# A change to a kernel

A Trainium2 kernel in raw Bass. Each change is traced through the code before it is run; then its result is given, and at the end why.

## The inputs

From the reference program:

~~~python
kernel_name = 'mk_adj_ffn_d1_adj_r2_523c96'
~~~

The reference program's inputs, by name, type and shape:

~~~text
x: float32 [4096, 512]
adj: float32 [4096, 4096]
L0_gnn_key: float32 [4096, 512]
L0_gnn_value: float32 [4096, 512]
L0_gnn_Wq: float32 [512, 512]
L0_gnn_bq: float32 [512]
L0_gnn_Wk: float32 [512, 512]
L0_gnn_bk: float32 [512]
L0_gnn_Wv: float32 [512, 512]
L0_gnn_bv: float32 [512]
L0_gnn_Wm: float32 [512, 512]
L0_gnn_bm: float32 [512]
L0_ffn_Wg: float32 [512, 8]
L0_ffn_bg: float32 [8]
L0_ffn_We: float32 [8, 512, 512]
L0_ffn_be: float32 [8, 512]
~~~

## The kernel

This version passes the check below. Parts that the changes do not touch are left out, as marked.

~~~python
from contextlib import ExitStack
import concourse.bass as bass
from concourse import mybir
F32 = mybir.dt.float32
F16 = mybir.dt.float16
U32 = mybir.dt.uint32
ALU = mybir.AluOpType
ACT = mybir.ActivationFunctionType
AX_X = mybir.AxisListType.X
P = 128
NEG = -1e9
THRESHOLD = 1e-5
EPS = 1e-5
WS = 16.0
def graph_attention_moe_kernel(nc, x, adj, keyT, valueT, Wq, bq, Wk, bk, Wv, bv, WmT, bm, Wg, bg, WeT, be, outs):
    N, D = x.shape
    E = WeT.shape[0]
    KC = D // P
    T = N // P
    GT = D // P
# ... lines 21 to 23 left out
    C = N // CW
    MT = CW // P
    HALVES = len(outs)
    TH = T // HALVES
    NH = N // HALVES
    REGION = TH + 1
    DUMMY = E * REGION
# ... lines 31 to 35 left out
    TOKS = 16
    ROW = D + 2
    RING = 16
    YB = 4
    BEHIND = 3
# ... lines 41 to 43 left out
    TABLE_STEPS = 25
    assert TOKS % RING == 0 and len(OF_HALF) == SEQ and LEAD + PAIRS == BLOCKS and (T % HALVES) == 0
    PIECES = 4
    WP = D // 2
    assert E * 2 == TH and E == C and CW == D
# ... lines 49 to 55 stand in the diff
            return ctx.enter_context(nc.sbuf_tensor(name, shape, dt))
        def sem(name):
            return ctx.enter_context(nc.semaphore(name))
        key_region = sb("key_region", [P, 2 * KC * N], F16)
        val_region = sb("val_region", [P, 2 * T * D], F16)
        work = sb("work", [P, WORK], F32)
# ... lines 62 to 65 left out
        raw = val_region[:, 0:8 * KC * D].bitcast(F32).rearrange("p (w k d) -> p w k d", w=4, k=KC)
        wq_raw, wk_raw, wv_raw, wmT_raw = (raw[:, i] for i in range(4))
        w_split = val_region[:, 8 * KC * D:16 * KC * D].rearrange("p (w h k d) -> p w h k d", w=4, h=2, k=KC)
        wq, wk, wv, wmT = (w_split[:, i] for i in range(4))
        taken = [0]
        def carve(words):
            at = taken[0]
            taken[0] += words
            assert taken[0] <= WORK, taken
            return work[:, at:at + words]
        foldA = carve(KC * D).bitcast(F16).rearrange("p (h k d) -> p h k d", h=2, k=KC)
        foldV = carve(KC * D).bitcast(F16).rearrange("p (h k d) -> p h k d", h=2, k=KC)
        key_in = carve(KC * GW).rearrange("p (k n) -> p k n", k=KC)
        val_in = carve(KC * GW).rearrange("p (k n) -> p k n", k=KC)
        x_in = carve(GT * D).rearrange("p (t d) -> p t d", t=GT)
        vT = carve(KC * GW).bitcast(F16).rearrange("p (h k n) -> p h k n", h=2, k=KC)
        xnT = carve(KC * GW).bitcast(F16).rearrange("p (h k n) -> p h k n", h=2, k=KC)
        r_junk = carve(D)
        q_out = carve(KC * GW).bitcast(F16).rearrange("p (t h k n) -> p t h k n", t=GT, h=2, k=KC)
        g_row = carve(D)
# ... lines 86 to 89 left out
        taken[0] = 0
        w = carve(N)
        p_split = carve(N).bitcast(F16).rearrange("p (c h n) -> p c (h n)", c=C, h=2)
        adj_in = carve(ADJ * CW).rearrange("p (c n) -> p c n", c=ADJ)
        pT = carve(PTR * MT * P).bitcast(F16).rearrange("p (b f n) -> p b f n", b=PTR, f=2 * MT)
        s_adj = carve(2 * CW).rearrange("p (b n) -> p b n", b=2)
        prob = carve(2 * CW).rearrange("p (b n) -> p b n", b=2)
        q_in = carve(KC * P).bitcast(F16).rearrange("p (h k n) -> p h k n", h=2, k=KC)
        row_split = carve(D).bitcast(F16)
        row_hi_part, row_lo_part = row_split[:, 0:D], row_split[:, D:2 * D]
        ynT = carve(KC * P).bitcast(F16).rearrange("p (f n) -> p f n", f=2 * KC)
# ... lines 101 to 109 stand in the diff
        k_real = q1_words[0:1, BLOCKS * E:BLOCKS * E + BLOCKS]
        is_spare = q1_words[0:1, BLOCKS * E + BLOCKS:BLOCKS * E + 2 * BLOCKS]
        later = q1_words[:, 0:P]
        passed = q1_words[:, P:P + 2 * E].rearrange("p (i e) -> p i e", i=2)
        assert BLOCKS * (E + 2) <= KC * P
        taken[0] = 0
        be_all = carve(E * D).rearrange("p (e d) -> p e d", e=E)
        tokT = carve(YB * KC * P).bitcast(F16).rearrange("p (b h k n) -> p b h k n", b=YB, h=2, k=KC)
        y_tmp = carve(2 * D).rearrange("p (b d) -> p b d", b=2)
        assert taken[0] <= 12288
        moe_words = val_region[:, :].bitcast(F32)
        y_out = moe_words[:, 0:RING * D].rearrange("p (b d) -> p b d", b=RING)
        tok_in = [work[:, at:at + ROW] for at in range(12288, 12288 + YB * ROW, ROW)]
        tok_in += [moe_words[:, at:at + ROW] for at in range(RING * D, RING * D + (TOKS - YB) * ROW, ROW)]
        row_last = moe_words[:, RING * D + (TOKS - YB) * ROW:RING * D + (TOKS - YB + 1) * ROW]
        assert len(tok_in) == TOKS and 12288 + YB * ROW <= 14848
        ident = sb("ident", [P, P], F32)
        ones = sb("ones", [P, P], F32)
        neg_half = sb("neg_half", [P, GT], F32)
        c_row = sb("c_row", [P, D], F32)
# ... lines 130 to 142 left out
        moments = sb("moments", [P, GT, 2], F32)
        var_eps = sb("var_eps", [P, GT], F32)
        rstd = sb("rstd", [P, GT], F32)
# ... lines 146 to 164 left out
        picked = sb("picked", [P, E], F16)
        tri = sb("tri", [P, P], F32)
        tri_half = sb("tri_half", [P, P], F16)
        ones_half = sb("ones_half", [P, P], F16)
        row_ids = sb("row_ids", [P, TH], F32)
# ... lines 170 to 176 stand in the diff
        slots_u = sb("slots_u", [P, 2], U32)
        gate_last = sb("gate_last", [P, 2], F32)
        slots_last = sb("slots_last", [P, 2], U32)
        blocks_u = sb("blocks_u", [P, E], U32)
        blocks_f = [sb(f"blocks_f{i}", [P, E + E // 2], F32) for i in range(2)]
# ... lines 182 to 209 left out
        slots = [nc.dram_tensor(f"slots{h}", ((DUMMY + 1) * P, ROW), F32, kind="Internal").ap() for h in range(HALVES)]
# ... lines 211 to 270 left out
        exp_done = sem("exp_done")
        p_hi = sem("p_hi")
# ... lines 273 to 285 left out
        we_loaded = [sem(f"we_loaded{e}") for e in range(E)]
# ... lines 287 to 293 left out
        row_hi = sem("row_hi")
# ... lines 295 to 299 left out
        gate_mm = sem("gate_mm")
        gate_step = sem("gate_step")
        egap_done = sem("egap_done")
        pick_step = sem("pick_step")
        rank_mm = sem("rank_mm")
        slot_step = sem("slot_step")
        gate_put = sem("gate_put")
        slotted = sem("slotted")
        tables_step = sem("tables_step")
        slots_reset = sem("slots_reset")
        tables_done = sem("tables_done")
        overlaps_done = sem("overlaps_done")
        padded = [sem(f"padded{h}") for h in range(HALVES)]
        tok_loaded = [sem(f"tok_loaded{b}") for b in range(TOKS)]
        tok_meta = sem("tok_meta")
        tokT_mm = sem("tokT_mm")
        tokT_hi = sem("tokT_hi")
        tokT_lo = sem("tokT_lo")
        y_mm = sem("y_mm")
# ... lines 319 to 324 stand in the diff
            def __init__(self, first):
                self.first, self.h = first, OF_HALF[first]
                self.at = OF_HALF[:first].count(self.h) + self.h * BLOCKS
                self.b2, self.bank, self.b8, self.b16 = first % 2, first % YB, first % RING, first % TOKS
            def count(self, back=0):
                return self.first - back + 1
            def uses(self, n, back=0):
                return (self.first - back) // n + 1
            def added(self, back):
                return self.uses(RING, back) * 16 + PRIMED
            def has(self, back):
                return self.first >= back
            def beside(self, back):
                return self.has(back) and OF_HALF[self.first - back] == self.h
# ... lines 339 to 344 left out
        def _(sp):
# ... lines 346 to 349 left out
            with nc.allow_non_contiguous_dma(reason="small bias columns"):
# ... lines 351 to 353 left out
                sp.dma_start(bg_all[:, :], bg.rearrange("(a e) -> a e", a=1).to_broadcast([P, E])).then_inc(b_loaded, 16)
            sp.dma_start(bm_row, bm.rearrange("(a d) -> a d", a=1)).then_inc(b_loaded, 16)
            def load_group(g):
                sp.dma_start(val_in, valueT_v[:, :, bass.ds(g * GW, GW)]).then_inc(val_loaded, 16)
                sp.dma_start(x_in, x_groups[:, bass.ds(g * GT, GT), :]).then_inc(x_loaded, 16)
                sp.dma_start(key_in, keyT_v[:, :, bass.ds(g * GW, GW)]).then_inc(key_loaded, 16)
            load_group(0)
            with sp.Fori(0, G - 1) as g:
                sp.wait_ge(val_lo, g + 1)
                sp.dma_start(val_in, valueT_v[:, :, bass.ds(g * GW + GW, GW)]).then_inc(val_loaded, 16)
                sp.wait_ge(xnT_mm, g * GT + GT)
                sp.wait_ge(r_done, g * GT + GT)
                sp.dma_start(x_in, x_groups[:, bass.ds(g * GT + GT, GT), :]).then_inc(x_loaded, 16)
                sp.wait_ge(key_lo, g + 1)
                sp.dma_start(key_in, keyT_v[:, :, bass.ds(g * GW + GW, GW)]).then_inc(key_loaded, 16)
                sp.wait_ge(proj_lo, g * 8 + 8)
                sp.dma_start(q_dram[bass.ds(g * GT, GT)].rearrange("t p f -> p t f"),
# ... lines 371 to 385 left out
            def residual_io(t, h):
# ... lines 387 to 389 left out
                sp.dma_start(out_tiles[h][t - h * TH], x1_out).then_inc(x1_stored, 16)
# ... lines 391 to 394 left out
            def turn_probs(t, c):
                sp.wait_ge(p_lo, t * C + c + 1)
                settle()
                if not (is0(t) and c < PTR):
# ... lines 399 to 405 left out
            def attend_io(t, h=None, last=False):
                turn_probs(t - 1, 0)
                turn_probs(t - 1, 1)
                adjacency(t, 4)
                adjacency(t, 5)
                turn_probs(t - 1, 2)
                adjacency(t, 6)
                turn_probs(t - 1, 3)
                if h is not None:
                    residual_io(t - 2, h)
                adjacency(t, 7)
                for c in range(ADJ, C):
                    turn_probs(t - 1, c)
                    if not last and c < C - 1:
                        adjacency(t + 1, c - ADJ)
                    if c == 4 and h is not None:
                        turn_rows(t - 2)
                if not last:
                    sp.wait_ge(s_mm, t * C + C)
                    settle()
                    sp.dma_start(q_in, q_dram[t + 1]).then_inc(q_loaded, 16)
                    adjacency(t + 1, C - 1 - ADJ)
            def pad_regions(h):
                sp.wait_ge(tables_done, h + 1)
                for e in range(E):
                    at = sp.value_load(pad_at[0:1, h, e:e + 1], min_val=0, max_val=(DUMMY - 1) * P)
                    sp.dma_start(slots[h][bass.ds(at, P), :], pad_row[:, :]).then_inc(padded[h], 16)
            for c in range(ADJ, C):
                adjacency(0, c)
            for c in range(ADJ):
                adjacency(1, c)
            attend_io(1)
# ... lines 438 to 453 stand in the diff
                    sp.wait_ge(tokT_mm, st.count(TOKS))
                    sp.wait_ge(tok_meta, st.count(TOKS))
                at = sp.value_load(tab_row[0:1, bass.ds(st.at, 1)], min_val=0, max_val=DUMMY * P)
                sp.dma_start(tok_in[st.b16], slots[st.h][bass.ds(at, P), :]).then_inc(tok_loaded[st.b16], 16)
            def expert_ready(e):
                sp.wait_ge(we_loaded[e], 48)
                sp.sem_inc(we_ready, 1)
            sp.wait_ge(padded[0], 16 * E)
            for b in range(RING):
                sp.wait_ge(y_added[b], PRIMED)
            sp.wait_ge(slotted, 32 * TH)
# ... lines 465 to 467 left out
            sp.wait_ge(tables_done, 1)
# ... lines 469 to 475 left out
            sp.dma_start(out_tiles[1][TH - 1], x1_out).then_inc(x1_stored, 16)
# ... lines 477 to 493 left out
            for st in lead[21:23]:
                load_block(st)
            expert_ready(6)
            load_block(lead[23])
            expert_ready(7)
            for st in lead[24:]:
                load_block(st)
            pad_regions(1)
            sp.wait_ge(slotted, 32 * T)
            sp.wait_ge(padded[1], 16 * E)
            for st in rest:
                load_block(st)
            for b in range(RING):
                sp.wait_ge(y_added[b], 16 * len(range(b, SEQ, RING)) + PRIMED)
        @block.gpsimd
        def _(pool):
            nc.gpsimd.memset(ident[:, :], 0.0).then_inc(ident_step, 1)
# ... lines 511 to 518 left out
            nc.gpsimd.memset(tri[:, :], 1.0).then_inc(ident_step, 1)
            nc.gpsimd.memset(pad_row[:, :], 0.0).then_inc(ident_step, 1)
            pool.wait_ge(ident_step, 4)
            nc.gpsimd.affine_select(out=tri[:, :], in_=tri[:, :], compare_op=ALU.is_gt, fill=0.0, base=0,
                                    pattern=[[1, P]], channel_multiplier=-1).then_inc(pads_ready, 1)
            for dst, step, n, base, per_row in ((pad_row[:, D:D + 1], 0, 1, NH, 1), (block_no[:, :], -2, 2, 0, 1), (row_ids[:, :], P, TH, 0, 1),
# ... lines 525 to 528 left out
            for h in range(HALVES):
                for q in range(4):
                    rows = P // 4
                    part = slice(q * rows, (q + 1) * rows)
                    nc.gpsimd.dma_start(outs[h][NH + q * rows:NH + (q + 1) * rows, :], pad_row[part, 0:D]
                                        ).then_inc(y_added[8 * h + 2 * q], 16)
                    nc.gpsimd.dma_start(slots[h][DUMMY * P + q * rows:DUMMY * P + (q + 1) * rows, :], pad_row[part, :]
                                        ).then_inc(y_added[8 * h + 2 * q + 1], 16)
            with pool.Fori(0, G) as g:
                pool.wait_ge(var_done, g + 1)
                nc.gpsimd.tensor_tensor(rstd[:, :], var_eps[:, :], neg_half[:, :], ALU.pow).then_inc(rstd_done, 1)
            def settle():
                pool.sem_inc(wait_passed_pool, 1)
            def inverse_deviation(t):
                pool.wait_ge(yvar_done, t + 1)
                settle()
                nc.gpsimd.tensor_tensor(rstd[:, 0:1], var_eps[:, 0:1], neg_half[:, 0:1], ALU.pow).then_inc(yrstd_done, 1)
            def scatter_row(t, h, i):
                if i:
                    pool.wait_ge(slotted, t * 32 + 16)
# ... lines 549 to 555 stand in the diff
                settle()
                nc.gpsimd.indirect_dma_start(
                    out=slots[h], out_offset=bass.IndirectOffsetOnAxis(ap=where[:, i:i + 1], axis=0),
                    in_=row, in_offset=None).then_inc(slotted, 16)
            def scatter_rows(t, h):
                scatter_row(t, h, 0)
                scatter_row(t, h, 1)
            with pool.Fori(0, TH) as t:
                inverse_deviation(t)
                scatter_rows(t, 0)
            with pool.Fori(TH, T - 2) as t:
                inverse_deviation(t)
                scatter_rows(t, 1)
            inverse_deviation(T - 2)
            inverse_deviation(T - 1)
            def add_block(st):
                pool.wait_ge(y_scaled, st.count())
                settle()
# ... lines 574 to 581 stand in the diff
                        pool.wait_ge(y_added[(st.first - back) % RING], overlap + (st.added(back) - 16))
                        settle()
                nc.gpsimd.indirect_dma_start(
                    out=outs[st.h], out_offset=bass.IndirectOffsetOnAxis(ap=tok_id(st.b16), axis=0),
                    in_=y_out[:, st.b8, :], in_offset=None, compute_op=ALU.add).then_inc(y_added[st.b8], 16)
            for b in range(RING):
                pool.wait_ge(y_added[b], PRIMED)
                settle()
            pool.wait_ge(x1_stored, 16 * TH)
# ... lines 591 to 602 left out
        def _(act):
            def split_weights(pairs, loaded):
                for o in range(KC):
                    act.wait_ge(loaded[o], 32)
                    for dst, src in pairs:
                        nc.scalar.activation(dst[:, 0, o, :], src[:, o, :], ACT.Copy, scale=WS).then_inc(w_hi, 1)
            split_weights(((wq, wq_raw), (wk, wk_raw)), wqk_loaded)
            split_weights(((wv, wv_raw), (wmT, wmT_raw)), wvm_loaded)
            for i in range(2 * KC):
                act.wait_ge(fold_mm, i + 1)
                dst = (foldA if i < KC else foldV)[:, 0, i % KC, :]
                nc.scalar.activation(dst, ps[:, i, :], ACT.Copy, scale=1.0 / WS).then_inc(fold_hi, 1)
            def split_values(g):
                act.wait_ge(val_loaded, g * 16 + 16)
                if not is0(g):
                    act.wait_ge(proj_mm, g * 8 - 4)
                nc.scalar.activation(vT[:, 0], val_in, ACT.Copy).then_inc(val_hi, 1)
            def project(g, last=False):
                def turned(s):
                    act.wait_ge(xnT_mm, g * GT + s + 1)
                    if s == 0 and not is0(g):
                        act.wait_ge(proj_mm, g * 8)
                    nc.scalar.activation(xnT[:, 0, :, s * P:(s + 1) * P],
                                         tr_bank(s).rearrange("p (k n) -> p k n", k=KC), ACT.Copy).then_inc(xnT_hi, 1)
                for s in range(GT):
                    act.wait_ge(proj_mm, g * 8 + s + 1)
                    nc.scalar.activation(v[:, 0, g * GT + s, :], mm_bank(s), ACT.Copy).then_inc(proj_hi, 1)
# ... lines 630 to 633 left out
                for j in range(KC):
                    if j == (0 if last else 1):
                        act.wait_ge(key_loaded, g * 16 + 16)
                        nc.scalar.activation(kT[:, g, 0], key_in, ACT.Copy).then_inc(key_hi, 1)
                    act.wait_ge(proj_mm, g * 8 + 4 + j + 1)
                    if j == 0 and not is0(g):
# ... lines 640 to 645 left out
            with act.Fori(1, G - 1) as g:
                project(g)
            project(G - 1, last=True)
            def absolute(t, c):
                act.wait_ge(s_read, t * C + c + 1)
                if not is0(t):
                    act.wait_ge(p_hi, t * C - C + c + 1)
                nc.scalar.activation(w[:, c * CW:(c + 1) * CW], s_adj[:, c % 2, :], ACT.Abs).then_inc(abs_done, 1)
            def exponent(t, c):
                if c == 0:
                    act.wait_ge(bias_done, t + 1)
                if not (is0(t) and c < 2):
                    act.wait_ge(p_lo, t * C + c - 1)
                nc.scalar.activation(prob[:, c % 2, :], w[:, c * CW:(c + 1) * CW], ACT.Exp,
                                     bias=exp_bias[:, :], scale=1.0 / SS,
                                     accum_out=sum_part[:, c:c + 1]).then_inc(exp_done, 1)
                if not is0(t):
                    act.wait_ge(pT_loaded[c % PTR], (t - 1) * 16 * (C // PTR) + 16 * (c // PTR + 1))
                nc.scalar.activation(p_split[:, c, 0:CW], w[:, c * CW:(c + 1) * CW], ACT.Exp,
                                     bias=exp_bias[:, :], scale=1.0 / SS).then_inc(p_hi, 1)
# ... lines 666 to 677 left out
            def piece_high(i, q):
                act.wait_ge(piece_loaded, i * (PIECES * 16) + (q + 1) * 16)
                if not (is0(i) and q == 0):
                    act.wait_ge(piece_stored, i * (PIECES * 16) + q * 16)
                nc.scalar.activation(we_halves[:, 0, :], we_stage, ACT.Copy, scale=WS).then_inc(piece_hi, 1)
            def load_expert(e):
# ... lines 684 to 691 stand in the diff
                    exponent(t - 1, c)
                if stores:
                    store_piece(t - 3, 3)
                if splits:
                    load_piece(t - 2, 0)
                absolute(t, 0)
                if last:
                    load_expert(0)
                exponent(t - 1, 4)
                absolute(t, 1)
                if last:
                    load_expert(1)
                for c in range(5, C):
                    exponent(t - 1, c)
                absolute(t, 2)
                if splits:
                    piece_high(t - 2, 0)
                absolute(t, 3)
                if last:
                    load_expert(2)
                if splits:
                    store_piece(t - 2, 0)
                    load_piece(t - 2, 1)
                if routes:
                    split_rows(t - 2)
                absolute(t, 4)
                if splits:
                    piece_high(t - 2, 1)
                absolute(t, 5)
                if splits:
                    store_piece(t - 2, 1)
                    load_piece(t - 2, 2)
                absolute(t, 6)
                if splits:
                    piece_high(t - 2, 2)
                    store_piece(t - 2, 2)
                    load_piece(t - 2, 3)
                if routes and not last:
                    gap_exponent(t - 2)
                absolute(t, 7)
                if splits:
                    piece_high(t - 2, 3)
            def split_rows(t):
# ... lines 735 to 741 stand in the diff
            attend(1, False)
            attend(2, True, True)
            with act.Fori(3, TH + 2) as t:
                attend(t, True, True, True)
            attend(TH + 2, True, stores=True)
            with act.Fori(TH + 3, T - 1) as t:
                attend(t, True)
            act.wait_ge(piece_stored, 16 * PIECES * 2 * E)
            attend(T - 1, True)
            for c in range(C):
                exponent(T - 1, c)
# ... lines 753 to 760 stand in the diff
                if st.has(YB):
                    act.wait_ge(y_mm, st.count(YB))
                nc.scalar.activation(tokT[:, st.bank, 0], tokT_bank(st.b2).rearrange("p (k n) -> p k n", k=KC),
                                     ACT.Copy).then_inc(tokT_hi, 1)
            def block_gate(st):
                act.wait_ge(y_biased, st.count())
                if st.has(RING):
                    act.wait_ge(y_added[st.b8], st.added(RING))
                nc.scalar.activation(y_out[:, st.b8, :], y_tmp[:, st.b2, :], ACT.Copy,
# ... lines 770 to 773 left out
                block_hi(st)
            for st in lead:
                block_hi(st.ahead())
                block_gate(st)
                if st.first == 0:
# ... lines 779 to 786 stand in the diff
                    gap_exponent(T - 1)
            for st in rest:
                if st.first + AHEAD < SEQ:
                    block_hi(st.ahead())
                block_gate(st)
        @block.vector
        def _(dve):
            def settle():
                dve.sem_inc(wait_passed, 1)
            nc.vector.memset(ones[:, :], 1.0).then_inc(ones_ready, 1)
# ... lines 797 to 811 left out
            for wide, col in ((bk_wide, bk_col), (bv_wide, bv_col)):
                for k in range(KC):
                    nc.vector.tensor_scalar(wide[:, 0, k, :], ones[:, :], col[:, k:k + 1], None, ALU.mult)
            nc.vector.tensor_copy(bq_split[:, :, 0], bq_col[:, :]).then_inc(b_hi, 1)
            dve.wait_ge(b_hi, 1)
            for wide, col in ((bk_wide, bk_col), (bv_wide, bv_col)):
                for k in range(KC):
                    nc.vector.scalar_tensor_tensor(wide[:, 1, k, :], ones[:, :], col[:, k:k + 1], wide[:, 0, k, :],
# ... lines 820 to 846 left out
            def spread(g):
# ... lines 848 to 853 left out
                for s in range(GT):
                    last = nc.vector.bn_aggr(moments[:, s, :], stats[:, s, :])
                last.then_inc(moments_done, 1)
                dve.wait_ge(moments_done, g + 1)
                nc.vector.tensor_scalar(var_eps[:, :], moments[:, :, 1], EPS, None, ALU.add).then_inc(var_done, 1)
            def normalize(g):
                dve.wait_ge(rstd_done, g + 1)
                for s in range(GT):
                    nc.vector.tensor_scalar(x_in[:, s, :], x_in[:, s, :], moments[:, s, 0:1], rstd[:, s:s + 1],
                                            ALU.subtract, ALU.mult).then_inc(xn_done, 1)
            def project(g, last=False):
# ... lines 865 to 869 left out
                def key_bias(s):
                    dve.wait_ge(xn_done, g * GT + s + 1)
                    if not (is0(g) and s == 0):
# ... lines 873 to 886 left out
                nc.vector.tensor_copy(r_all[:, bass.ds(g * GT, GT)], r_tmp[:, :]).then_inc(r_kept, 1)
# ... lines 888 to 907 left out
            with dve.Fori(1, G - 1) as g:
# ... lines 909 to 911 left out
            def row_consts(t):
                nc.vector.tensor_copy(r_cur[:, :], r_all[:, bass.ds(t, 1)]).then_inc(rcur_done, 1)
# ... lines 914 to 933 left out
            def low_half(t, c):
                dve.wait_ge(p_hi, t * C + c + 1)
                nc.vector.tensor_tensor(p_split[:, c, CW:2 * CW], prob[:, c % 2, :], p_split[:, c, 0:CW],
                                        ALU.subtract).then_inc(p_lo, 1)
            def inverse_sum(t):
                dve.wait_ge(exp_done, t * C + C)
# ... lines 940 to 946 left out
            def residual(t):
# ... lines 948 to 950 left out
                if not is0(t):
                    dve.wait_ge(x1_stored, t * 16)
                nc.vector.scalar_tensor_tensor(x1_out, o_last if isl(t, T) else o_bank, inv_sum[:, :], x_res, ALU.mult,
# ... lines 954 to 960 left out
            def route_stats(t):
                dve.wait_ge(x1_done, t + 1)
                nc.vector.bn_stats(stats[:, 0, :], x1_out).then_inc(ystats_done, 1)
                dve.wait_ge(ystats_done, t + 1)
                settle()
                nc.vector.bn_aggr(moments[:, 0, :], stats[:, 0, :]).then_inc(ymom_done, 1)
                dve.wait_ge(ymom_done, t + 1)
# ... lines 968 to 982 stand in the diff
                def step(ins):
                    n[0] += 1
                    ins.then_inc(done, 1)
                    dve.wait_ge(done, t * per_tile + n[0])
                return step
# ... lines 988 to 997 left out
                settle()
                step(nc.vector.max_index(top_idx[:, :], top8[:, :], logits[:, :]))
                step(nc.vector.tensor_copy(top_idx_f[:, :], top_idx[:, :]))
                step(nc.vector.tensor_tensor(gap[:, :], top8[:, 1:2], top8[:, 0:1], ALU.subtract))
            def route_gates(t):
# ... lines 1003 to 1008 stand in the diff
                step = stepper(pick_step, t, PICK_STEPS)
                nc.vector.tensor_scalar(pick[:, 0, :], iota_e[:, :], top_idx_f[:, 0:1], None, ALU.is_equal)
                step(nc.vector.tensor_scalar(pick[:, 1, :], iota_e[:, :], top_idx_f[:, 1:2], None, ALU.is_equal))
                step(nc.vector.tensor_tensor(picked[:, :], pick[:, 0, :], pick[:, 1, :], ALU.add))
            def route_slots(t, h):
                step = stepper(slot_step, t, SLOT_STEPS)
                dve.wait_ge(rank_mm, t + 1)
                step(nc.vector.tensor_tensor(slot_of[:, :], rank_bank, next_slot[:, :], ALU.add))
                for i in range(2):
                    step(nc.vector.tensor_tensor_reduce(out=slot_junk[:, :], in0=pick[:, i, :], in1=slot_of[:, :],
# ... lines 1019 to 1025 stand in the diff
            row0 = slice(0, 1)
            def count_blocks(h):
                step = stepper(tables_step, h, TABLE_STEPS)
                nc.vector.tensor_copy(pad_at[row0, h, :], next_slot[row0, :])
                step(nc.vector.scalar_tensor_tensor(blocks_u[:, :], next_slot[:, :], float(P - 1),
                                                    region_start[:, :], ALU.add, ALU.subtract))
# ... lines 1032 to 1035 left out
                step(nc.vector.tensor_copy(blocks_f[0][:, Z:], blocks_u[:, :]))
                nc.vector.tensor_scalar(region_gap[:, :], blocks_f[0][:, Z:], -1.0, float(REGION), ALU.mult, ALU.add)
            def sum_blocks(h):
                step = stepper(tables_step, h, TABLE_STEPS, 4)
                for i, back in enumerate((1, 2, 4)):
# ... lines 1041 to 1046 stand in the diff
                    step(nc.vector.tensor_scalar(blocks_f[0][:, Z:], blocks_f[1][:, Z:], nd[:, :], None, ALU.add))
                else:
                    nc.vector.tensor_copy(spans[:, 2:4], block_no[:, :])
            def spread_blocks(h):
                step = stepper(tables_step, h, TABLE_STEPS, 9 if h else 7)
                ends, k_of = (blocks_f[0], k_real) if h else (blocks_f[1], iota_k)
                per_step = lambda row: row.rearrange("p (a e) -> p a e", a=1).to_broadcast([1, BLOCKS, E])
                step(nc.vector.tensor_tensor(behind[:, :, :],
                                             iota_k[:, :].rearrange("p (b a) -> p b a", a=1).to_broadcast([1, BLOCKS, E]),
                                             per_step(ends[row0, Z:]), ALU.is_ge))
                step(nc.vector.reduce_sum(tab_f[:, 1, :], behind[:, :, :], AX_X))
                step(nc.vector.tensor_tensor(behind[:, :, :], behind[:, :, :], per_step(region_gap[row0, :]), ALU.mult))
                step(nc.vector.reduce_sum(tab_f[:, 0, :], behind[:, :, :], AX_X))
                step(nc.vector.tensor_tensor(tab_f[:, 0, :], tab_f[:, 0, :], k_of[:, :], ALU.add))
            def mark_blocks(h):
                step = stepper(tables_step, h, TABLE_STEPS, 14 if h else 12)
                if h:
                    step(nc.vector.tensor_scalar(is_spare[:, :], tab_f[:, 0, :], 0.0, None, ALU.is_lt))
                    step(nc.vector.scalar_tensor_tensor(tab_f[:, 0, :], is_spare[:, :], float(DUMMY + BLOCKS), tab_f[:, 0, :],
                                                        ALU.mult, ALU.add))
                step(nc.vector.tensor_scalar(tab_f[:, 0, :], tab_f[:, 0, :], float(DUMMY), None, ALU.min))
                of_half = slice(h * BLOCKS, (h + 1) * BLOCKS)
                nc.vector.tensor_scalar(tab_row[:, of_half], tab_f[:, 0, :], float(P), None, ALU.mult)
                nc.vector.tensor_scalar(tab_expert[:, of_half], tab_f[:, 1, :], float(E - 1), None, ALU.min
                                        ).then_inc(tables_done, 1)
            def span_blocks(h):
                step = stepper(tables_step, h, TABLE_STEPS, 17 if h else 13)
                for i, x in enumerate((x_k, x_ahead)):
                    last = nc.vector.tensor_scalar(passed[:, i, :], blocks_f[1][:, Z:], x, None, ALU.is_le)
                step(last)
                for i, at in enumerate((at_k, at_ahead)):
                    step(nc.vector.tensor_tensor_reduce(out=slot_junk[:, :], in0=passed[:, i, :], in1=region_gap[:, :],
                                                        scale=1.0, scalar=0.0, op0=ALU.mult, op1=ALU.add, accum_out=at))
                for x, at in ((x_k, at_k), (x_ahead, at_ahead)):
                    last = nc.vector.tensor_scalar(at, at, x, float(P), ALU.add, ALU.mult)
# ... lines 1082 to 1088 stand in the diff
                if h:
                    step(nc.vector.scalar_tensor_tensor(span, at_k, 0.0, span, ALU.is_lt, ALU.max))
                else:
                    step(nc.vector.scalar_tensor_tensor(span, last_tile, float(TH * E), span, ALU.is_ge, ALU.max))
# ... lines 1093 to 1107 stand in the diff
                    low_half(t - 1, c)
                row_consts(t)
                times_adj(t, 0)
                low_half(t - 1, 3)
                mask(t, 0)
# ... lines 1113 to 1127 left out
                if counts:
                    count_blocks(0)
                if h is not None:
                    route_rows(t - 2)
                times_adj(t, 4)
                inverse_sum(t - 1)
                if h is not None:
                    route_low(t - 2, h)
# ... lines 1136 to 1155 stand in the diff
                    route_gates(t - 2)
# ... lines 1157 to 1162 stand in the diff
                    route_slots(t - 2, h)
            attend(1)
            dve.wait_ge(pads_ready, 6)
            nc.vector.tensor_copy(tri_half[:, :], tri[:, :]).then_inc(halves_ready, 1)
            first_slots(0)
# ... lines 1168 to 1174 stand in the diff
                low_half(T - 1, c)
                if c == 0:
                    route_top2(T - 3)
                if c == 2:
                    route_gates(T - 3)
# ... lines 1180 to 1188 left out
            def block_lo(st):
                dve.wait_ge(tok_loaded[st.b16], st.uses(TOKS) * 16)
                if st.has(TOKS):
                    dve.wait_ge(y_added[st.b8], st.added(TOKS))
                nc.vector.tensor_copy(tok_id(st.b16), tok_in[st.b16][:, D:D + 1])
                nc.vector.tensor_copy(tok_gate(st.b16), tok_in[st.b16][:, D + 1:D + 2]).then_inc(tok_meta, 1)
# ... lines 1195 to 1197 left out
            def block_bias(st):
                e = dve.value_load(tab_expert[0:1, bass.ds(st.at, 1)], min_val=0, max_val=E - 1)
                dve.wait_ge(y_mm, st.count())
                if st.has(2):
                    dve.wait_ge(y_scaled, st.count(2))
                nc.vector.scalar_tensor_tensor(y_tmp[:, st.b2, :], y_bank(st.bank), 1.0 / WS, be_all[:, e, :],
# ... lines 1204 to 1208 left out
            dve.wait_ge(tables_done, 1)
            for st in lead:
# ... lines 1211 to 1233 left out
                if st.first == 15:
                    mark_blocks(1)
                if st.first == 16:
                    span_blocks(1)
            dve.wait_ge(tables_done, 2)
# ... lines 1239 to 1243 left out
        def _(pe):
# ... lines 1245 to 1273 left out
            nc.tensor.matmul(ps[:, 1, :], ones[0:1, :], bm_row[:, :], start=True, stop=False)
# ... lines 1275 to 1288 left out
            def project(g):
                def turn(s):
                    pe.wait_ge(xn_done, g * GT + s + 1)
                    if not is0(g):
# ... lines 1293 to 1299 left out
                for s in range(GT):
                    if s == 0:
                        pe.wait_ge(val_lo, g + 1)
                    if not is0(g):
# ... lines 1304 to 1317 left out
            with pe.Fori(1, G) as g:
                project(g)
            assert C == G and not C % 2
            def scores(t, c):
                q = q_in
                if is0(t):
# ... lines 1324 to 1328 left out
                elif c == 0:
                    pe.wait_ge(q_loaded, 16 if is0(t) else t * 16)
                if not (is0(t) and c < SB):
# ... lines 1332 to 1335 left out
            def times_values(t, c):
                pe.wait_ge(pT_loaded[c % PTR], t * 16 * (C // PTR) + 16 * (c // PTR + 1))
                if c == 0 and isl(t, T):
                    pe.wait_ge(s_read, T * C)
                elif c == 0 and not is0(t):
                    pe.wait_ge(x1_done, t)
                bank = o_last if isl(t, T) else o_bank
# ... lines 1343 to 1350 left out
            def gate_logits(t):
                pe.wait_ge(ynT_loaded, t * 16 + 16)
                if not is0(t):
# ... lines 1354 to 1362 left out
            def attend(t, routes):
                scores(t, 0)
                scores(t, 1)
                for c in range(C):
                    if c >= LAG:
                        times_values(t - 1, c - LAG)
                    elif routes:
                        times_values(t - 2, C + c - LAG)
                    if c == 6 and routes:
                        ranks(t - 2)
                    if c + 2 < C:
                        scores(t, c + 2)
                    if c == 4 and routes:
                        gate_logits(t - 2)
# ... lines 1377 to 1379 left out
            attend(1, False)
            pe.wait_ge(wg_lo, 1)
            pe.wait_ge(halves_ready, 1)
            with pe.Fori(2, T - 1) as t:
                attend(t, True)
# ... lines 1385 to 1403 left out
            def turn_block(st):
                pe.wait_ge(tok_loaded[st.b16], st.uses(TOKS) * 16)
                if st.has(2):
# ... lines 1407 to 1411 left out
            def multiply_block(st):
                e = pe.value_load(tab_expert[0:1, bass.ds(st.at, 1)], min_val=0, max_val=E - 1)
                pe.wait_ge(we_ready, e + 1)
                pe.wait_ge(tokT_lo, st.count())
                if st.has(YB):
# ... lines 1417 to 1424 left out
            pe.wait_ge(tables_done, 1)
# ... lines 1426 to 1438 left out
            pe.wait_ge(tables_done, 2)
# ... lines 1440 to 1443 left out
def kernel(x, adj, L0_gnn_key, L0_gnn_value, L0_gnn_Wq, L0_gnn_bq, L0_gnn_Wk, L0_gnn_bk, L0_gnn_Wv, L0_gnn_bv,
# ... lines 1445 to 1449 left out
    laid_out = {
# ... lines 1451 to 1455 left out
        "WeT": np.asarray(L0_ffn_We).transpose(0, 2, 1), "be": L0_ffn_be,
# ... lines 1457 to 1468 left out
~~~

## The check

Each version is built for the chip and then run in the instruction-level simulator with its race detector on. The run must end, and the outputs must be finite and agree with the reference within bounds. A version can fail by a data race, a semaphore race, a deadlock, NaN or inf, wrong values, a read of memory that it has not written, or a refusal by the build. The simulator fills memory that was never written with NaN and refuses most reads of bytes that still belong to an earlier tile.

## Change 1, to the kernel above

~~~diff
--- before.py
+++ after.py
@@ -49,7 +49,7 @@
     PRIMED = 16
     SS = WS * float(N) ** 0.5
     assert D == 512 and GW == 512 and SS == 1024.0
-    WORK = 17922
+    WORK = 17924
     ctx = ExitStack()
     with ctx:
         def sb(name, shape, dt):
@@ -101,9 +101,10 @@
         x_res = carve(D)
         x1_out = carve(D)
         row_buf = carve(ROW)
-        yn, row_id, row_gate = row_buf[:, 0:D], row_buf[:, D:D + 1], row_buf[:, D + 1:D + 2]
         q1_words = carve(KC * P)
         q_in1 = q1_words.bitcast(F16).rearrange("p (h k n) -> p h k n", h=2, k=KC)
+        carve(ROW - KC * P)
+        row_before = work[:, taken[0] - ROW:taken[0]]
         we_stage = q1_words[:, 0:WP]
         we_halves = q1_words[:, WP:2 * WP].bitcast(F16).rearrange("p (h o) -> p h o", h=2)
         behind = q1_words[0:1, 0:BLOCKS * E].rearrange("p (b e) -> p b e", b=BLOCKS)
@@ -170,7 +171,7 @@
         pad_row = sb("pad_row", [P, ROW], F32)
         region_start = sb("region_start", [P, E], F32)
         next_slot = sb("next_slot", [P, E], F32)
-        slots_after = tri[:, :].rearrange("p (t e) -> p t e", t=TH)
+        slots_after = [words[:, :].rearrange("p (t e) -> p t e", t=TH) for words in (tri, ones)]
         slot_of = sb("slot_of", [P, E], F32)
         slot_junk = sb("slot_junk", [P, E], F32)
         slots_f = sb("slots_f", [P, 2], F32)
@@ -319,6 +320,7 @@
         y_biased = sem("y_biased")
         y_scaled = sem("y_scaled")
         y_added = [sem(f"y_added{b}") for b in range(RING)]
+        row_at = lambda t: (row_last if isl(t, T) else row_before if isl(t, T - 1) else row_buf)
         is0 = lambda g: isinstance(g, int) and g == 0
         isl = lambda g, n: isinstance(g, int) and g == n - 1
         class Step:
@@ -438,16 +440,23 @@
             with sp.Fori(2, TH + 2) as t:
                 attend_io(t, 0)
             attend_io(TH + 2, 1)
+            attend_io(TH + 3, 1)
             pad_regions(0)
-            with sp.Fori(TH + 3, T - 1) as t:
+            with sp.Fori(TH + 4, T - 1) as t:
                 attend_io(t, 1)
             attend_io(T - 1, 1, last=True)
+            def load_bias(e):
+                sp.wait_ge(exp_done, (T - 1) * C + e + 1)
+                sp.wait_ge(p_hi, (T - 1) * C + e + 1)
+                sp.dma_start(be_all[:, e, :], be[e:e + 1, :].to_broadcast([P, D])).then_inc(we_loaded[e], 16)
             for c in range(5):
                 turn_probs(T - 1, c)
+                load_bias(c)
                 if c == 3:
                     residual_io(T - 2, 1)
             for c in range(5, C):
                 turn_probs(T - 1, c)
+                load_bias(c)
             turn_rows(T - 2)
             def load_block(st):
                 if st.has(TOKS):
@@ -549,7 +558,7 @@
                 else:
                     pool.wait_ge(slot_step, t * SLOT_STEPS + SLOT_STEPS)
                 settle()
-                row = row_last if isl(t, T) else row_buf
+                row = row_at(t)
                 gates, where = (gate_last, slots_last) if isl(t, T) else (gate, slots_u)
                 nc.gpsimd.tensor_copy(row[:, D + 1:D + 2], gates[:, i:i + 1]).then_inc(gate_put, 1)
                 pool.wait_ge(gate_put, t * 2 + i + 1)
@@ -574,8 +583,9 @@
                 if any(st.beside(back) for back in range(1, BEHIND)):
                     k = st.at - st.h * BLOCKS
                     overlap = pool.value_load(overlaps[k:k + 1, st.h:st.h + 1], min_val=0, max_val=16)
-                if st.has(BEHIND):
-                    pool.wait_ge(y_added[(st.first - BEHIND) % RING], st.added(BEHIND))
+                behind = next((back for back in range(BEHIND, 2 * BEHIND) if st.beside(back)), None)
+                if behind:
+                    pool.wait_ge(y_added[(st.first - behind) % RING], st.added(behind))
                     settle()
                 for back in range(1, BEHIND):
                     if st.beside(back):
@@ -684,8 +694,6 @@
                 act.wait_ge(s_mm, (T - 1) * C + e + 1)
                 for a in range(2):
                     nc.scalar.dma_start(we_parts[:, 2 * e + a], we_dram[2 * e + a]).then_inc(we_loaded[e], 16)
-            def load_bias(e):
-                nc.scalar.dma_start(be_all[:, e, :], be[e:e + 1, :].to_broadcast([P, D])).then_inc(we_loaded[e], 16)
             def attend(t, routes, splits=False, stores=False):
                 last = isl(t, T)
                 for c in range(4):
@@ -735,7 +743,7 @@
                 act.wait_ge(yn_done, t + 1)
                 if not is0(t):
                     act.wait_ge(ynT_loaded, t * 16)
-                nc.scalar.activation(row_hi_part, row_last[:, 0:D] if isl(t, T) else yn, ACT.Copy).then_inc(row_hi, 1)
+                nc.scalar.activation(row_hi_part, row_at(t)[:, 0:D], ACT.Copy).then_inc(row_hi, 1)
             def gap_exponent(t):
                 act.wait_ge(gate_step, t * GATE_STEPS + 6)
                 nc.scalar.activation(egap[:, :], gap[:, :], ACT.Exp).then_inc(egap_done, 1)
@@ -753,8 +761,6 @@
                 if c == 3:
                     gap_exponent(T - 3)
             act.wait_ge(p_hi, T * C)
-            load_bias(0)
-            load_bias(1)
             split_rows(T - 2)
             def block_hi(st):
                 act.wait_ge(tokT_mm, st.count())
@@ -779,8 +785,6 @@
                     split_rows(T - 1)
                 if st.first in (0, 2, 3, 4, 6):
                     load_expert((3, None, 4, 5, 6, None, 7)[st.first])
-                if st.first in (0, 1, 3, 4, 5, 6):
-                    load_bias((2, 3, None, 4, 5, 6, 7)[st.first])
                 if st.first == 1:
                     gap_exponent(T - 2)
                 if st.first == 8:
@@ -968,15 +972,15 @@
                 nc.vector.tensor_scalar(var_eps[:, 0:1], moments[:, 0, 1:2], EPS, None, ALU.add).then_inc(yvar_done, 1)
             def route_rows(t):
                 dve.wait_ge(yrstd_done, t + 1)
-                if not is0(t) and not isl(t, T):
+                if not is0(t) and not isl(t, T) and not isl(t, T - 1):
                     dve.wait_ge(slotted, t * 32)
-                nc.vector.tensor_scalar(row_last[:, 0:D] if isl(t, T) else yn, x1_out, moments[:, 0, 0:1], rstd[:, 0:1],
+                nc.vector.tensor_scalar(row_at(t)[:, 0:D], x1_out, moments[:, 0, 0:1], rstd[:, 0:1],
                                         ALU.subtract, ALU.mult).then_inc(yn_done, 1)
             def route_low(t, h):
                 dve.wait_ge(row_hi, t + 1)
-                last = isl(t, T)
-                nc.vector.tensor_copy(row_last[:, D:D + 1] if last else row_id, row_ids[:, bass.ds(t - h * TH, 1)])
-                nc.vector.tensor_tensor(row_lo_part, row_last[:, 0:D] if last else yn, row_hi_part,
+                row = row_at(t)
+                nc.vector.tensor_copy(row[:, D:D + 1], row_ids[:, bass.ds(t - h * TH, 1)])
+                nc.vector.tensor_tensor(row_lo_part, row[:, 0:D], row_hi_part,
                                         ALU.subtract).then_inc(row_lo, 1)
             def stepper(done, t, per_tile, first=0):
                 n = [first]
@@ -1003,6 +1007,8 @@
                 gates = gate_last if isl(t, T) else gate
                 step = stepper(gate_step, t, GATE_STEPS, 6)
                 dve.wait_ge(egap_done, t + 1)
+                if isl(t, T - 1):
+                    dve.wait_ge(slotted, t * 32)
                 step(nc.vector.tensor_scalar(den[:, :], egap[:, :], 1.0, None, ALU.add))
                 step(nc.vector.reciprocal(gates[:, 0:1], den[:, :]))
                 step(nc.vector.tensor_tensor(gates[:, 1:2], gates[:, 0:1], egap[:, :], ALU.mult))
@@ -1019,7 +1025,7 @@
                                                         scale=1.0, scalar=0.0, op0=ALU.mult, op1=ALU.add,
                                                         accum_out=slots_f[:, i:i + 1]))
                 step(nc.vector.tensor_tensor(next_slot[:, :], count_bank, next_slot[:, :], ALU.add))
-                nc.vector.tensor_copy(slots_after[:, bass.ds(t - h * TH, 1), :],
+                nc.vector.tensor_copy(slots_after[h][:, bass.ds(t - h * TH, 1), :],
                                       next_slot[:, :].rearrange("p (a e) -> p a e", a=1))
                 step(nc.vector.tensor_copy((slots_last if isl(t, T) else slots_u)[:, :], slots_f[:, :]))
             Z = E // 2
@@ -1041,6 +1047,7 @@
                     src, dst = blocks_f[i % 2], blocks_f[(i + 1) % 2]
                     step(nc.vector.tensor_tensor(dst[:, Z:], src[:, Z:], src[:, Z - back:Z - back + E], ALU.add))
                 if h:
+                    dve.wait_ge(slotted, 32 * (T - 1))
                     step(nc.vector.tensor_scalar(nd[:, :], blocks_f[1][:, Z + E - 1:Z + E], -1.0, float(BLOCKS), ALU.mult, ALU.add))
                     nc.vector.tensor_scalar(k_real[:, :], iota_k[:, :], nd[row0, :], None, ALU.subtract)
                     nc.vector.tensor_scalar(spans[:, 2:4], block_no[:, :], nd[:, :], None, ALU.subtract)
@@ -1082,7 +1089,7 @@
                 step(last)
                 step(nc.vector.tensor_scalar(at_k, at_k, float(P - 1), None, ALU.add))
                 for at, tile in ((at_k, last_tile), (at_ahead, first_tile)):
-                    step(nc.vector.tensor_scalar(later, slots_after.rearrange("p t e -> p (t e)"), at, None, ALU.is_le))
+                    step(nc.vector.tensor_scalar(later, slots_after[h].rearrange("p t e -> p (t e)"), at, None, ALU.is_le))
                     step(nc.vector.reduce_sum(tile, later, AX_X))
                 step(nc.vector.tensor_tensor(span, last_tile, first_tile, ALU.subtract))
                 step(nc.vector.tensor_scalar(span, span, float(TH), None, ALU.is_ge))
@@ -1093,15 +1100,13 @@
                 nc.vector.tensor_scalar(overlaps[:, h:h + 1], span, 16.0, None, ALU.mult
                                         ).then_inc(overlaps_done, 1)
             def first_slots(h):
-                if h:
-                    dve.wait_ge(tables_done, h)
                 nc.vector.tensor_copy(next_slot[:, :], region_start[:, :]).then_inc(slots_reset, 1)
                 dve.wait_ge(slots_reset, h + 1)
             def piece_low(i, q):
                 dve.wait_ge(piece_hi, i * PIECES + q + 1)
                 nc.vector.scalar_tensor_tensor(we_halves[:, 1, :], we_stage, WS, we_halves[:, 0, :],
                                                ALU.mult, ALU.subtract).then_inc(piece_lo, 1)
-            def attend(t, h=None, counts=False):
+            def attend(t, h=None, counts=False, spreads=False):
                 splits = h == 0
                 last = isl(t, T)
                 for c in range(3):
@@ -1136,20 +1141,18 @@
                 mask(t, 4)
                 if splits:
                     piece_low(t - 2, 1)
-                if counts:
+                if spreads:
                     dve.wait_ge(piece_stored, 16 * PIECES * 2 * E)
                     sum_blocks(0)
                 times_adj(t, 5)
                 mask(t, 5)
-                if counts:
+                if spreads:
                     spread_blocks(0)
                 times_adj(t, 6)
                 mask(t, 6)
                 if splits:
                     piece_low(t - 2, 2)
                 if counts:
-                    mark_blocks(0)
-                    span_blocks(0)
                     first_slots(1)
                 if h is not None and not last:
                     route_top2(t - 2)
@@ -1157,6 +1160,9 @@
                 times_adj(t, 7)
                 mask(t, 7)
                 softmax_bias(t)
+                if spreads:
+                    mark_blocks(0)
+                    span_blocks(0)
                 if splits:
                     piece_low(t - 2, 3)
                 if h is not None and not last:
@@ -1168,7 +1174,8 @@
             with dve.Fori(2, TH + 2) as t:
                 attend(t, 0)
             attend(TH + 2, 1, counts=True)
-            with dve.Fori(TH + 3, T - 1) as t:
+            attend(TH + 3, 1, spreads=True)
+            with dve.Fori(TH + 4, T - 1) as t:
                 attend(t, 1)
             attend(T - 1, 1)
             for c in range(5):
~~~

### Trace

1. The diff, in order.
   - WORK goes from 17922 to 17924, and `carve(ROW - KC * P)` plus `row_before` make a 514-word view over q1_words and two new words.
   - `slots_after` becomes a pair over `tri` and `ones`. `row_at` picks row_last, row_before or row_buf.
   - SP: `attend_io(TH + 3, 1)` is peeled and precedes `pad_regions(0)`. `load_bias` moves from ACT to SP, into be_all on we_loaded[e].
   - Pool: `row_at` in the scatter, and a new rule for the older wait in `add_block`.
   - ACT: the bias loads go, and split_rows uses `row_at`.
   - DVE: the `slotted` wait for tile T-2 moves to route_gates. sum_blocks(1) gains `slotted`. first_slots(1) loses tables_done. The half-0 tables are spread over attends TH+2 and TH+3.

2. Sizes. D = 512, ROW = 514, KC = 4. `assert E * 2 == TH and E == C` with experts 0 to 7 gives E = 8, TH = 16, T = 32, N = 4096. The second carve list is w 4096, p_split 4096, adj_in 2048 (ADJ = 4), pT 2048 (PTR = 4), s_adj 1024, prob 1024, five 512-word buffers, row_buf 514 and q1 512. That is 17922, and the extra two make 17924. The last 514 words are q1_words plus the new pair, so `row_before` is in bounds. The growth is 8 bytes a partition.

3. Can row_before meet other users of q1_words? `isl(t, T - 1)` means the integer T-2. Piece staging ends with 16·4·16 = 1024 on piece_stored, which DVE awaits before sum_blocks(0). `behind`, `passed` and `later` of half 0 are used on DVE in attend 19, long before tile 30's row. For half 1, the first q1_words write is `k_real`, and `dve.wait_ge(slotted, 32 * (T - 1))` = 992 stands ahead of it. That count covers both scatters of tiles 0 to 30. ACT's row_hi read is upstream through row_low and the rank chain. Closed by that wait.

4. Tile T-2 no longer waits for slotted in route_rows. What did that wait protect besides row_buf? It protected `gate` and `slots_u`, which Pool reads. route_gates(T-2) now waits `slotted, t * 32` = 960 before writing gate, and slots_u follows in route_slots on DVE. Tile T-1 has gate_last and slots_last. Closed.

5. load_bias on SP. be_all starts at word 0 and each expert takes 512 words, so be_all[e] is w chunk e. The last printed readers of chunk e are the two Exp activations of tile T-1, which increment exp_done and p_hi. SP waits for both at (T-1)·8+e+1. turn_probs(T-1, e) already waited for p_lo at that count, so no new cycle appears. we_loaded[e] receives 16+16 from ACT and 16 from SP, and its one printed wait needs the full 48. block_bias reads be_all after y_mm, downstream of we_ready. Closed.

6. Tables. count_blocks(0) in attend 18 copies pad_at and blocks_u from next_slot, then first_slots(1) resets it. sum, spread, mark and span in attend 19 read blocks_f, region_gap, tab_f and slots_after[0], none of which route_slots(16) changes, because half 1 now writes `ones`. The step numbers run 0–4, 4–7, 7–12, 12, 13, as before. SP waits for tables_done 1 only after issuing adjacency(19, 7), so DVE reaches mark_blocks(0). The printed reads of `ones` are setup reads; left-out lines hold any others.

7. add_block. Before, every block f waited for y_added of f-3, whichever half it belonged to. By induction on Pool, all blocks up to f-3 had landed. Now it waits for one block only: the nearest of backs 3, 4, 5 in its own half. Does that still cover all older blocks of the half?
   - Steady lead, all half 0: f waits f-3, f-1 waited f-4. Covered.
   - Steady alternation: f waits f-4, f-2 waited f-6, and back 2 is the overlap test. Covered.

8. The transition is the remaining place. OF_HALF's line is left out; suppose, from `LEAD + PAIRS == BLOCKS`, `lead` and `rest`, L half-0 blocks, then alternating pairs, then half 1. Let L be the lead's length, at least 25.
   - Pairs beginning with half 1: block L finds no partner and waits for nothing, where it used to wait for L-3. Block L+1 (half 0) tests L-1 at back 2 and waits for L-2 at back 3. L-1 had waited for L-4. Nobody has waited for L-3.
   - Pairs beginning with half 0: block L waits for L-3, L+1 (half 1) for nothing, L+2 tests L and waits for L-1. Nobody has waited for L-2.
   Either order leaves one half-0 block open, in that nobody has waited for it itself.

9. Does something else order it? L-2 and L-3 each have their own semaphore, and the Trainium skill's DMA page says two DMAs through one engine or queue are not ordered. The ring waits `st.added(RING)` and `st.added(TOKS)` come sixteen blocks later. The printed x1_stored and slotted waits do not count these additions. Later half-0 blocks wait for L-1 or newer, so the open block has no wait of its own before several of them.

10. Do the bytes meet? Every token goes to two experts of a half, and an expert has about 512 rows, or four to five blocks. The open block and one three to seven places later in the half often belong to neighbouring experts at similar token positions, so some output rows very probably coincide. The overlap table is consulted for backs 1 and 2 only. The same DMA page warns that an accumulate reads and later writes its destination with nothing holding the bytes between.

11. Weighing. The buffer moves, the bias loads and the table split close. The end of the pairs closes too: the first tail block waits at back 3 or 4, and its predecessors took the rest. What remains is the lost induction at the supposed lead-to-pairs border, two accumulating DMAs into outs[0] with no wait for the earlier one itself between them. The forecast is a data race, with doubt because OF_HALF is unseen and the shared rows depend on the data.

Verdict before the run: it fails with a data race (chance of passing: 36 in 100).

### Result

The version failed with a semaphore race.

~~~text
SemaphoreRace: DVE (I-7674) waits for semaphore $207 slotted >= 992, which can be met by Pool (I-2604) (incremented it to 976), Pool (I-2634) (incremented it to 992) and also by Pool (I-2604) (incremented it to 976), Pool (I-2686) (incremented it to 1008): on hardware the wait may pass after either.
~~~

## Trying a fix

DVE's wait for `slotted >= 992` is the line `dve.wait_ge(slotted, 32 * (T - 1))` that the change put into `sum_blocks(1)`. Each scatter adds 16, so 976 and 992 are tile 30's two scatters and 1008 is tile 31's first. `scatter_row` waits on `slotted` only for `i == 1`; tile 31's first scatter waits only for `slot_step`. Its `row_last`, `gate_last` and `slots_last` need no older scatter to be complete. `sum_blocks(1)` likely follows `route_slots` of tile 31, so the 1008 increment is ordered neither after the wait nor after I-2634, and its 16 can stand in for the missing ones. A repair must order that scatter after 992. Waiting on Pool does so without moving DVE's wait into left-out code. The other added `slotted` wait, 960 in `route_gates`, precedes tile 30's `slot_step`.

~~~diff
--- before.py
+++ after.py
@@ -557,4 +557,7 @@
                     pool.wait_ge(slotted, t * 32 + 16)
                 else:
+                    if isl(t, T):
+                        pool.wait_ge(slotted, t * 32)
+                        settle()
                     pool.wait_ge(slot_step, t * SLOT_STEPS + SLOT_STEPS)
                 settle()
~~~

Tile 31's first scatter now follows 992 on Pool, so 1008 comes after every increment that DVE's wait counts. Pool waits only for scatters that it has already issued, so no cycle arises, and no count changes. The larger risk is a fault behind this one: step 8's open block of half 0 at the supposed border from lead to pairs, whose accumulate may meet a later one on the same rows of `outs[0]`. That keeps the chance below even. Chance of passing: 38 in 100.

The patched version passed the check.

The run confirms that the added Pool wait removes the reported race, and no second fault showed at `add_block`; the patched version was not run on a chip. It is a cure and gives up the overlap of tile 31's first scatter with tile 30's second. That scatter did not wait "only for `slot_step`": `pool.wait_ge(gate_put, t * 2 + i + 1)` follows. DVE's wait could instead stand before tile 31's last `slot_step`, or ask for 1024, the count of all the scatters, if the left-out Pool lines let it be reached. So "A repair must order that scatter after 992" is too strict. Neither alternative was run.

## Why change 1 failed

A later increment is safe if ordered after the wait, or after the increments that the wait counted. The Trainium skill's DMA page warns of two DMAs in flight on one semaphore. Before the change, DVE waited on `slotted` in `route_rows` for each of tiles 1 to 30, ahead of releasing that tile's scatters.

A chip could be harmed too (not run): tile 30's second scatter reads `row_before`, whose words `k_real` overwrites after the wait.

The trace in hindsight. Step 3 went wrong: "That count covers both scatters of tiles 0 to 30." It treated 992 as naming particular DMAs and did not ask which further increments could be in flight. `count_blocks(1)` needs the `next_slot` that tile 31's `route_slots` leaves, and the last step of `route_slots` releases that tile's first scatter. The calls themselves stand in left-out lines; the message shows that the scatter was not held behind the wait. Step 4's wait for 960 is sound because tile 30's scatters are issued only after DVE has passed it.

Step 9 cited unordered DMAs for `y_added`, but the idea was never applied to `slotted`, so the close in step 11, "The buffer moves", is false.

The fault forecast in steps 8 to 10 lies in `add_block` lines that the patched version keeps unchanged, and the check reported nothing there. The order in `OF_HALF` is left out and the overlap of rows was an estimate, so the pass does not show that every pair of blocks with shared rows is ordered for other inputs.

To carry over. When a change adds a wait on a DMA semaphore for less than its final count, check whether a later DMA on that semaphore can be issued before the wait passes and before the earlier DMAs land; if so, the count does not identify the earlier ones.
